# A change to a kernel

A Trainium2 kernel in Tile for eight cores. Each change is traced through the code before it is run; then its result is given, and at the end why.

## The inputs

From the reference program:

~~~python
kernel_name = 'mk_adaln_d1_jaxref_r4_85f897'
~~~

The reference program's inputs, by name, type and shape, before any split over the cores:

~~~text
L0_attn_x: bfloat16 [1, 2048, 1024]
L0_attn_Wq: bfloat16 [1024, 1024]
L0_attn_Wk: bfloat16 [1024, 256]
L0_attn_Wv: bfloat16 [1024, 256]
L0_attn_Wo: bfloat16 [1024, 1024]
L0_ffn_route_w: bfloat16 [8, 1024]
L0_ffn_A: bfloat16 [8, 16, 1024]
L0_ffn_Bw: bfloat16 [8, 1024, 16]
L0_c: bfloat16 [1, 1024]
L0_wmod: bfloat16 [1024, 6144]
~~~

## The kernel

This version passes the check below.

~~~python
from contextlib import ExitStack
import numpy as np
import concourse.bass as bass
from concourse import mybir
F32 = mybir.dt.float32
BF = mybir.dt.bfloat16
FP16 = mybir.dt.float16
U32 = mybir.dt.uint32
ACT = mybir.ActivationFunctionType
ALU = mybir.AluOpType
AX = mybir.AxisListType
ET = mybir.EngineType
PSUM = bass.MemoryType.PSUM
GROUPS = [list(range(8))]
MESH = ("core_a", "core_b", "hbm")
SCALE = 1.0 / float(np.sqrt(32.0))
STAND = 3.3 / (0.7978845608 * 32.0)
NC = 8
CT = 256
TK = 32
def input_shard_spec():
    return {
        "L0_attn_Wq": (None, MESH),
        "L0_attn_Wk": (None, MESH),
        "L0_attn_Wv": (None, MESH),
    }
def _tables():
    import ml_dtypes
    bf = ml_dtypes.bfloat16
    inv = (1.0 / 500000.0 ** (np.arange(0, 32, 2, dtype=np.float32) / 32)).astype(np.float32)
    fr = np.outer(np.arange(2048, dtype=np.float32), inv).astype(np.float32)
    c, s = np.cos(fr), np.sin(fr)
    cc = np.concatenate([c, c], 1).reshape(16, 128, 32).transpose(1, 0, 2)
    ss = np.concatenate([s, s], 1).reshape(16, 128, 32).transpose(1, 0, 2)
    rope = np.stack([cc, ss], 2).reshape(128, 16 * 2 * 32).astype(np.float16)
    eye = np.eye(128, dtype=np.float32)
    i = np.arange(128)
    pm = 0.25 * np.concatenate([i[:, None] // 4 == i[None, :] // 4, i[:, None] % 32 == i[None, :] % 32], 1)
    pm = np.ascontiguousarray(pm).astype(np.float32)
    cmask = np.where(i[None, :] <= i[:, None], 0.0, -3e38).astype(np.float32)
    iota = np.tile(np.arange(8, dtype=np.float32), (128, 1))
    f32c = np.ascontiguousarray(np.concatenate([eye, cmask, iota], 1)).astype(np.float32)
    km = np.where(i[None, :] < i[:, None], -1e30, 0.0)
    bfc = np.concatenate([km, eye], 1).astype(bf)
    return dict(rope=rope, pm=pm, f32c=f32c, bfc=bfc, eyeh=eye.astype(np.float16))
def kernel(tc, ins, outs):
    nc = tc.nc
    tb = {k: nc.inline_tensor(v, name="k_" + k) for k, v in _tables().items()}
    with ExitStack() as st:
        _body(tc, nc, ins, outs[0], tb, st)
def _after(tc, inst, dep):
    tc.add_manual_dep(inst.ins, dep.ins.name, mybir.DependencyInfo(
        mybir.DependencyClass.Sync, mybir.DependencyReason.DATA), reason="order")
def _body(tc, nc, ins, out, tb, st):
    x = ins["L0_attn_x"]
    cst = st.enter_context(tc.sbuf_pool(name="cst", bufs=1))
    big = st.enter_context(tc.sbuf_pool(name="big", bufs=1))
    wk = st.enter_context(tc.sbuf_pool(name="wk", bufs=3))
    ppool = st.enter_context(tc.sbuf_pool(name="pp", bufs=6))
    ps_s = st.enter_context(tc.tile_pool(name="ps_s", bufs=2, space=PSUM))
    ps_v = st.enter_context(tc.tile_pool(name="ps_v", bufs=1, space=PSUM))
    ps_m = st.enter_context(tc.tile_pool(name="ps_m", bufs=3, space=PSUM))
    def mm(shape, dt, name):
        return ps_m.tile(shape, dt, tag="mm", name=name)
    nc.scalar.preload_act_table_set("natural_log_exp_and_others")
    pid = nc.sync.partition_id()
    cb_ = cst.tile([128, 8], BF, name="c_in")
    nc.scalar.dma_start(out=cb_[:], in_=ins["L0_c"][0, :].rearrange("(p k) -> p k", k=8))
    wm = big.tile([128, 6, 8, 128], BF, name="wm")
    wmv = ins["L0_wmod"].rearrange("(p k) (m c) -> p k m c", k=8, m=6)
    def load_wm(m):
        return nc.sync.dma_start(out=wm[:, m], in_=wmv[:, :, m, bass.ds(pid * 128, 128)])
    xo = big.tile([128, NC, 256], BF, name="xo")
    xv = x[0].rearrange("(c s) (h d) -> h s c d", c=NC, h=4)
    xa = big.tile([128, NC, 256], BF, name="xa")
    xav = x[0].rearrange("(c r t) (h f) -> r (t h) c f", c=NC, r=8, h=4)
    nc.sync.dma_start(out=xa[:, 0, :], in_=xav[bass.ds(pid, 1), :, 0, :].rearrange("o p f -> (o p) f"))
    load_wm(1)
    load_wm(0)
    pmt = cst.tile([128, 2, 128], F32, name="pmt")
    nc.scalar.dma_start(out=pmt[:].rearrange("p a b -> p (a b)"), in_=tb["pm"][:, :])
    idh = cst.tile([128, 128], FP16, name="idh")
    nc.scalar.dma_start(out=idh[:], in_=tb["eyeh"][:, :])
    wqkv = big.tile([128, 8, 192], BF, name="wqkv")
    nc.sync.dma_start(out=wqkv[:, :, 0:128], in_=ins["L0_attn_Wq"].rearrange("(k p) n -> p k n", p=128))
    nc.sync.dma_start(out=wqkv[:, :, 128:160], in_=ins["L0_attn_Wk"].rearrange("(k p) n -> p k n", p=128))
    nc.sync.dma_start(out=wqkv[:, :, 160:192], in_=ins["L0_attn_Wv"].rearrange("(k p) n -> p k n", p=128))
    nc.sync.dma_start(out=xa[:, 1:NC, :], in_=xav[bass.ds(pid, 1), :, 1:NC, :].rearrange("o p c f -> (o p) c f"))
    rope = cst.tile([128, 16, 2, 32], FP16, name="rope")
    nc.sync.dma_start(out=rope[:].rearrange("p t a d -> p (t a d)"), in_=tb["rope"][:, :])
    fc = cst.tile([128, 264], F32, name="fc")
    nc.sync.dma_start(out=fc[:], in_=tb["f32c"][:, :])
    bfc = cst.tile([128, 256], BF, name="bfc")
    nc.sync.dma_start(out=bfc[:], in_=tb["bfc"][:, :])
    eyef, cmask, iota8 = fc[:, 0:128], fc[:, 128:256], fc[:, 256:264]
    kmask, idb = bfc[:, 0:128], bfc[:, 128:256]
    wo = big.tile([128, 8, 1024], BF, name="wo")
    an = big.tile([128, 1024], BF, name="an")
    rn = big.tile([8, 1024], BF, name="rn")
    bwn = big.tile([128, 8, 8, 16], BF, name="bwn")
    def late1(dep):
        for m in (2, 4, 3, 5):
            _after(tc, load_wm(m), dep)
        _after(tc, nc.sync.dma_start(out=an[:], in_=ins["L0_ffn_A"].rearrange("e r d -> (e r) d")), dep)
        _after(tc, nc.sync.dma_start(out=rn[:], in_=ins["L0_ffn_route_w"][:, :]), dep)
    def late2(dep):
        for h in range(4):
            _after(tc, nc.sync.dma_start(out=xo[32 * h:32 * h + 32, :, :], in_=xv[h, bass.ds(pid * TK, TK), :, :]), dep)
        wov = ins["L0_attn_Wo"].rearrange("(k p) n -> p k n", p=128)
        for k in range(0, 8, 2):
            _after(tc, nc.sync.dma_start(out=wo[:, k:k + 2], in_=wov[:, k:k + 2]), dep)
        _after(tc, nc.sync.dma_start(out=bwn[:], in_=ins["L0_ffn_Bw"].rearrange("e (j p) r -> p e j r", p=128)), dep)
    q4s = [big.tile([128, 2, 4, 64], FP16, name=f"q4_{c}") for c in range(NC)]
    k4s = [big.tile([128, 2, 2, 64], FP16, name=f"k4_{c}") for c in range(NC)]
    V = big.tile([128, 16, 33], BF, name="V")
    ones = cst.tile([128, 128], F32, name="ones")
    onesh = cst.tile([1, 128], FP16, name="onesh")
    half = cst.tile([128, 2], F32, name="half")
    Lst = cst.tile([128, NC, 8], F32, name="Lst")
    nc.gpsimd.memset(half[:, 0:1], -0.5)
    nc.gpsimd.memset(half[:, 1:2], 0.5)
    nc.gpsimd.memset(onesh[:], 1.0)
    nc.gpsimd.memset(V[:, :, 32:33], 1.0)
    nc.gpsimd.memset(ones[:], 1.0)
    def init_qk(c):
        nc.gpsimd.memset(q4s[c][:, :, :, 32:64], 0.0)
        nc.gpsimd.memset(k4s[c][:, :, :, 32:33], 1.0)
        nc.gpsimd.memset(k4s[c][:, :, :, 33:64], 0.0)
    kT2 = big.tile([128, 2, 2048], FP16, name="kT2")
    nc.vector.memset(kT2[64:128, 0, :], 0.0)
    nc.vector.memset(kT2[0:64, 1, :], 0.0)
    for c in range(2):
        init_qk(c)
    scs = cst.tile([128, 8, 3], BF, name="scs")
    def silu_c():
        cf = cst.tile([128, 8], F32, name="cf")
        nc.vector.tensor_copy(cf[:], cb_[:])
        ce = cst.tile([128, 8], F32, name="ce")
        nc.scalar.activation(ce[:], cf[:], ACT.Exp, scale=-1.0)
        nc.vector.tensor_scalar(ce[:], ce[:], 1.0, None, op0=ALU.add)
        nc.vector.reciprocal(ce[:], ce[:])
        nc.vector.tensor_tensor(cf[:], cf[:], ce[:], op=ALU.mult)
        res = cst.tile([128, 8], F32, name="res")
        nc.vector.tensor_copy(scs[:, :, 0], cf[:])
        nc.vector.tensor_tensor(res[:], cf[:], scs[:, :, 0], op=ALU.subtract)
        nc.vector.tensor_copy(scs[:, :, 1], res[:])
        nc.vector.tensor_tensor(res[:], res[:], scs[:, :, 1], op=ALU.subtract)
        nc.vector.tensor_copy(scs[:, :, 2], res[:])
    def mods(ms, tag):
        n = len(ms)
        pm = mm([128, n, 3], F32, "pm" + tag)
        for i, m in enumerate(ms):
            for k in range(8):
                nc.tensor.matmul(pm[:, i, :], lhsT=wm[:, m, k, :], rhs=scs[:, k, :],
                                 start=(k == 0), stop=(k == 7))
        mod1 = cst.tile([128, n], F32, name="mod1" + tag)
        nc.vector.tensor_reduce(mod1[:], pm[:], axis=AX.X, op=ALU.add)
        mod = cst.tile([128, 8, n], F32, name="mod" + tag)
        with tc.collective(replica_groups=GROUPS, shared_outs=[mod[:]], sems=1, stream="m" + tag) as cc:
            (recv,) = cc.sems
            inc = cc.remote_dma_broadcast_einops(mod[:], mod1[:], remote_sem=recv, repeat="R p f -> S p R f")
            cc.wait_inc(recv, inc, acquire=[mod[:]])
        return {m: mod[:, :, i] for i, m in enumerate(ms)}
    def ln_stats(srcs, tag, w):
        n = len(srcs)
        st6 = wk.tile([128, n, 6], F32, tag="st6" + tag, name="st6" + tag)
        mv = wk.tile([128, 2, n], F32, tag="mv" + tag, name="mv" + tag)
        for i, src in enumerate(srcs):
            nc.vector.bn_stats(st6[:, i, :], src)
            nc.vector.bn_aggr(mv[:, :, i], st6[:, i, :])
        return mv
    def ln_mean(mv, tag, w):
        n = mv.shape[2]
        pl = mm([128, 2, n], F32, "pl")
        nc.tensor.matmul(pl[:].rearrange("p a n -> p (a n)"), lhsT=pmt[:, w, :], rhs=mv[:].rearrange("p a n -> p (a n)"),
                         start=True, stop=True)
        ms = wk.tile([128, 2, n], F32, tag="ms" + tag, name="ms" + tag)
        nc.vector.tensor_copy(ms[:], pl[:])
        d = wk.tile([128, n], F32, tag="d" + tag, name="d" + tag)
        nc.vector.tensor_tensor(d[:], mv[:, 0, :], ms[:, 0, :], op=ALU.subtract)
        nc.vector.tensor_tensor(d[:], d[:], d[:], op=ALU.mult)
        return ms, d
    def ln_rstd(ms, d, tag, w):
        n = d.shape[1]
        pl2 = mm([128, n], F32, "pl2")
        nc.tensor.matmul(pl2[:], lhsT=pmt[:, w, :], rhs=d[:], start=True, stop=True)
        rs = wk.tile([128, n], F32, tag="rs" + tag, name="rs" + tag)
        nc.vector.scalar_tensor_tensor(rs[:], pl2[:], 1e-5, ms[:, 1, :], op0=ALU.add, op1=ALU.add)
        nc.gpsimd.tensor_tensor(rs[:], rs[:], half[:, 0:1].to_broadcast([128, n]), op=ALU.pow)
        return rs
    def xhat(src, ms, rs, i, tag):
        xh = wk.tile([128, 256], FP16, tag="xh" + tag, name="xh" + tag, bufs=4)
        nc.vector.tensor_scalar(xh[:], src, ms[:, 0, i:i + 1], rs[:, i:i + 1], op0=ALU.subtract, op1=ALU.mult)
        return xh
    def xh_transposed(xh, dst, order):
        pt = mm([128, 2, 128], FP16, "pth")
        for k in range(2):
            nc.tensor.transpose(pt[:, k, :], xh[:, k * 128:(k + 1) * 128], idh[:])
        nc.vector.tensor_copy(dst.rearrange("p (h k) t -> p k h t", h=4),
                              pt[:].rearrange("p k (%s) -> p k h t" % order, h=4))
    gathered = set()
    hTg = [big.tile([128, 8, 8, TK], FP16, name=f"hTg{c}") for c in range(NC)]
    def ln1(cs):
        t = "n%d" % len(cs)
        mv = ln_stats([xa[:, c, :] for c in cs], t, 0)
        yield 3
        ms, d = ln_mean(mv, t, 0)
        yield 2
        rs = ln_rstd(ms, d, t, 0)
        yield 2
        xhs = [xhat(xa[:, c, :], ms, rs, i, "1") for i, c in enumerate(cs)]
        yield 2
        for i, c in enumerate(cs):
            xh = xhs[i]
            hown = big.tile([128, 8, TK], FP16, name=f"hown{c}")
            xh_transposed(xh, hown[:], "t h")
            g = hTg[c]
            with tc.collective(replica_groups=GROUPS, shared_outs=[g[:]], sems=1, stream=f"h{c % 2}") as cc:
                (recv,) = cc.sems
                inc = cc.remote_dma_broadcast_einops(g[:], hown[:], remote_sem=recv, repeat="R p k t -> S p k R t")
                cc.wait_inc(recv, inc, acquire=[g[:]])
            gathered.add(c)
            yield 1
    P = {}
    def prep_post():
        M2 = mods((2, 4, 3, 5), "b")
        def gate(raw, name):
            sg = cst.tile([128, 8], F32, name=name + "_s")
            nc.vector.tensor_scalar(sg[:], raw, 0.0, 2.0, op0=ALU.is_ge, op1=ALU.mult)
            mg = cst.tile([128, 8], F32, name=name + "_m")
            nc.vector.tensor_scalar(mg[:], raw, -1.0, None, op0=ALU.mult)
            nc.vector.tensor_tensor(mg[:], mg[:], raw, op=ALU.max)
            nc.vector.tensor_scalar(mg[:], mg[:], 0.25, None, op0=ALU.max)
            nc.vector.tensor_scalar(sg[:], sg[:], -1.0, None, op0=ALU.add)
            nc.vector.tensor_tensor(mg[:], mg[:], sg[:], op=ALU.mult)
            return mg
        arr = big.tile([128, 8, 136], BF, name="arr")
        pa = mm([128, 8, 128], BF, "pa")
        for k in range(8):
            nc.tensor.transpose(pa[:, k, :], an[:, k * 128:(k + 1) * 128], idb)
        nc.vector.tensor_copy(arr[:, :, 0:128], pa[:])
        yield 1
        pr = mm([128, 8, 8], BF, "pr")
        for k in range(8):
            nc.tensor.transpose(pr[:, k, :], rn[:, k * 128:(k + 1) * 128], idb[0:8, 0:8])
        nc.vector.tensor_copy(arr[:, :, 128:136], pr[:])
        yield 2
        ga = gate(M2[2], "ga")
        gab = big.tile([128, 256], F32, name="gab")
        pg = mm([128, 256], F32, "pg")
        for h in range(4):
            dg = wk.tile([128, 2, 128], F32, tag="dg", name="dg")
            for k in range(2):
                nc.vector.tensor_scalar(dg[:, k, :], eyef, ga[:, h * 2 + k:h * 2 + k + 1], None, op0=ALU.mult)
            yield 2
            nc.tensor.matmul(pg[32 * h:32 * h + 32, :], lhsT=ones[:, 0:32], rhs=dg[:].rearrange("p a b -> p (a b)"),
                             start=True, stop=True, tile_position=(0, 32 * h), skip_group_check=True)
        nc.vector.tensor_copy(gab[:], pg[:])
        yield 1
        cb1 = cst.tile([128, 8], F32, name="cb1")
        nc.vector.tensor_scalar(cb1[:], M2[4], 1.0, None, op0=ALU.add)
        sbh = cst.tile([128, 8], FP16, name="sbh")
        nc.vector.tensor_copy(sbh[:], M2[3])
        ar = big.tile([128, 8, 144], FP16, name="ar")
        rf = wk.tile([128, 8, 8], F32, tag="rf", name="rf")
        nc.vector.tensor_tensor(rf[:], arr[:, :, 128:136], cb1[:].unsqueeze(2).to_broadcast([128, 8, 8]), op=ALU.mult)
        nc.vector.tensor_copy(ar[:, :, 128:136], rf[:])
        nc.vector.tensor_tensor(ar[:, :, 136:144], rf[:], ar[:, :, 128:136], op=ALU.subtract)
        for k in range(8):
            nc.vector.tensor_scalar(ar[:, k, 0:128], arr[:, k, 0:128], cb1[:, k:k + 1], None, op0=ALU.mult)
        yield 1
        pb_ = mm([1, 136], F32, "pbias")
        for k in range(8):
            nc.tensor.matmul(pb_[:], lhsT=sbh[:, k:k + 1], rhs=arr[:, k, :], start=(k == 0), stop=(k == 7))
        abf = cst.tile([1, 136], F32, name="abf")
        nc.vector.tensor_copy(abf[:], pb_[:])
        ab = cst.tile([1, 144], FP16, name="ab")
        nc.vector.tensor_copy(ab[:, 0:136], abf[:])
        nc.vector.tensor_tensor(ab[:, 136:144], abf[:, 128:136], ab[:, 128:136], op=ALU.subtract)
        yield 1
        gb = gate(M2[5], "gb")
        bwr = big.tile([128, 8, 8, 16], BF, name="bwr")
        for j in range(8):
            nc.vector.tensor_scalar(bwr[:, j], bwn[:, :, j, :], gb[:, j:j + 1], None, op0=ALU.mult)
        yield 2
        pb = mm([128, 8, 128], BF, "pb")
        for j in range(8):
            nc.tensor.transpose(pb[:, j, :], bwr[:, j].rearrange("p e r -> p (e r)"), idb)
        bwg = big.tile([128, 1024], BF, name="bwg")
        nc.vector.tensor_copy(bwg[:], pb[:].rearrange("p a b -> p (a b)"))
        P.update(gab=gab, ar=ar, ab=ab, bwg=bwg)
        yield 1
    qT = big.tile([128, 2, 2048], FP16, name="qT")
    wf = big.tile([128, 8, 192], FP16, name="wf")
    wb = cst.tile([1, 192], FP16, name="wb")
    kap = cst.tile([128, 1], F32, name="kap")
    def fold_wqkv(M):
        ca1 = cst.tile([128, 8], F32, name="ca1")
        nc.vector.tensor_scalar(ca1[:], M[1], 1.0, None, op0=ALU.add)
        sah = cst.tile([128, 8], FP16, name="sah")
        nc.vector.tensor_copy(sah[:], M[0])
        for k in range(8):
            nc.vector.tensor_scalar(wf[:, k, :], wqkv[:, k, :], ca1[:, k:k + 1], None, op0=ALU.mult)
        pb = mm([1, 192], F32, "pbq")
        for k in range(8):
            nc.tensor.matmul(pb[:], lhsT=sah[:, k:k + 1], rhs=wqkv[:, k, :], start=(k == 0), stop=(k == 7))
        nc.vector.tensor_copy(wb[:], pb[:])
    def stand_scale():
        sq = cst.tile([128, 8, 32], F32, name="sq")
        nc.vector.tensor_tensor(sq[:], wf[:, :, 128:160], wf[:, :, 128:160], op=ALU.mult)
        s1 = cst.tile([128, 1], F32, name="s1")
        nc.vector.tensor_reduce(s1[:], sq[:].rearrange("p a b -> p (a b)"), axis=AX.X, op=ALU.add)
        pk = mm([128, 1], F32, "pkap")
        nc.tensor.matmul(pk[:], lhsT=ones[:], rhs=s1[:], start=True, stop=True)
        nc.vector.tensor_copy(kap[:], pk[:])
        nc.gpsimd.tensor_tensor(kap[:], kap[:], half[:, 1:2], op=ALU.pow)
        nc.vector.tensor_scalar(kap[:], kap[:], -STAND, None, op0=ALU.mult)
    def exact_block0():
        q4, k4 = q4s[0], k4s[0]
        pt = mm([128, 3, 128], FP16, "pt0")
        for p in range(2):
            nc.tensor.transpose(pt[:, p, :], q4[:, 0, 2 * p:2 * p + 2, :].rearrange("p h d -> p (h d)"), idh[:])
        nc.tensor.transpose(pt[:, 2, :], k4[:, 0].rearrange("p j d -> p (j d)"), idh[:])
        qk0 = wk.tile([128, 3, 128], FP16, tag="qk0", name="qk0")
        nc.vector.tensor_copy(qk0[:], pt[:])
        yield 1
        mx = wk.tile([128, 2, 2], F32, tag="mx", name="mx")
        pdd = [mm([128, 2, 128], F32, "s00") for j in range(2)]
        for p in range(2):
            for j in range(2):
                nc.tensor.matmul(pdd[j][:, p, :], lhsT=qk0[64 * j:64 * j + 32, p, :],
                                 rhs=qk0[64 * j:64 * j + 32, 2, :], start=True, stop=True,
                                 tile_position=(64 * j, 0))
        for j in range(2):
            sm = wk.tile([128, 2, 128], F32, tag="sm", name="sm")
            nc.vector.tensor_tensor(sm[:], pdd[j][:], cmask.unsqueeze(1).to_broadcast([128, 2, 128]), op=ALU.add)
            nc.vector.tensor_reduce(mx[:, :, j], sm[:], axis=AX.X, op=ALU.max)
        nc.vector.tensor_scalar(q4[:, 0, :, 32], mx[:].rearrange("p a j -> p (a j)"), -1.0, None, op0=ALU.mult)
    first_mm = {}
    def qkv(c):
        q4, k4 = q4s[c], k4s[c]
        ps = mm([128, 2, 192], F32, "qkv")
        def rope_of(b0, n):
            bs = slice(b0, b0 + n)
            t0 = c * 2 + b0
            A = wk.tile([128, 2, 5, 32], FP16, tag="rA", name="rA")
            B = wk.tile([128, 2, 5, 32], FP16, tag="rB", name="rB")
            src = ps[:, bs, 0:160].rearrange("p b (h d) -> p b h d", d=32)
            nc.vector.tensor_tensor(A[:, bs], src, rope[:, t0:t0 + n, 0, :].unsqueeze(2).to_broadcast([128, n, 5, 32]), op=ALU.mult)
            nc.vector.tensor_tensor(B[:, bs], src, rope[:, t0:t0 + n, 1, :].unsqueeze(2).to_broadcast([128, n, 5, 32]), op=ALU.mult)
            nc.vector.tensor_tensor(q4[:, bs, :, 0:16], A[:, bs, 0:4, 0:16], B[:, bs, 0:4, 16:32], op=ALU.subtract)
            nc.vector.tensor_tensor(q4[:, bs, :, 16:32], A[:, bs, 0:4, 16:32], B[:, bs, 0:4, 0:16], op=ALU.add)
            def kb(t, lo):
                return t[:, bs, 4:5, lo:lo + 16].to_broadcast([128, n, 2, 16])
            nc.vector.tensor_tensor(k4[:, bs, :, 0:16], kb(A, 0), kb(B, 16), op=ALU.subtract)
            nc.vector.tensor_tensor(k4[:, bs, :, 16:32], kb(A, 16), kb(B, 0), op=ALU.add)
            nc.vector.tensor_copy(V[:, t0:t0 + n, 0:32], ps[:, bs, 160:192])
        def stand_of(b0, n):
            l1 = wk.tile([128, 2, 4], F32, tag="l1", name="l1")
            nc.vector.tensor_reduce(l1[:, b0:b0 + n], q4[:, b0:b0 + n, :, 0:32], axis=AX.X, op=ALU.add,
                                    apply_absolute_value=True)
            nc.vector.tensor_scalar(q4[:, b0:b0 + n, :, 32], l1[:, b0:b0 + n], kap[:, 0:1], None, op0=ALU.mult)
        for b in range(2):
            for k in range(8):
                i = nc.tensor.matmul(ps[:, b, :],
                                     lhsT=hTg[c][:, k, 4 * b:4 * b + 4, :].rearrange("p r t -> p (r t)"),
                                     rhs=wf[:, k, :], start=(k == 0), stop=False)
                if c not in first_mm:
                    first_mm[c] = i
                if k % 2 == 1 and k < 7:
                    yield 1
            nc.tensor.matmul(ps[:, b, :], lhsT=onesh[0:1, :], rhs=wb[:], start=False, stop=True)
            if c == 0:
                rope_of(b, 1)
                if b == 1:
                    stand_of(1, 1)
                    yield 2
                    yield from exact_block0()
            elif b == 1:
                rope_of(0, 2)
                stand_of(0, 2)
            yield 1
        yield 4
        pq = mm([128, 3, 256], FP16, "pq")
        for b in range(2):
            for p in range(2):
                nc.tensor.transpose(pq[:, p, b * 128:(b + 1) * 128],
                                    q4[:, b, 2 * p:2 * p + 2, :].rearrange("p h d -> p (h d)"), idh[:])
            nc.tensor.transpose(pq[:, 2, b * 128:(b + 1) * 128], k4[:, b].rearrange("p j d -> p (j d)"), idh[:])
        nc.vector.tensor_copy(kT2[0:64, 0, c * CT:(c + 1) * CT], pq[0:64, 2, :])
        nc.vector.tensor_copy(kT2[64:128, 1, c * CT:(c + 1) * CT], pq[64:128, 2, :])
        nc.vector.tensor_copy(qT[:, :, c * CT:(c + 1) * CT], pq[:, 0:2, :])
        yield 1
    ctx = {}
    cgs = {}
    def emit_S(stp):
        c, kb = stp["k"]
        off = max(0, kb - 2 * c) * 128
        s = ps_s.tile([128, 2, 2, CT], F32, tag="s", name="s")
        diag = kb >= 2 * c
        for j in range(2):
            if diag:
                nc.tensor.matmul(s[:, j, :, off:off + 128], lhsT=idb, rhs=kmask.unsqueeze(1).to_broadcast([128, 2, 128]),
                                 start=True, stop=False, skip_group_check=True)
            nc.tensor.matmul(s[:, j, :, off:], lhsT=kT2[:, j, kb * 128:(kb + 1) * 128],
                             rhs=qT[:, :, c * CT + off:(c + 1) * CT],
                             start=not diag, stop=True, skip_group_check=True)
        Pt = ppool.tile([128, 2, 2, CT], BF, tag="P", name="P")
        nc.scalar.activation(Pt[:, :, :, off:], s[:, :, :, off:], ACT.Exp, scale=SCALE)
        stp["P"] = Pt
    def emit_PV(stp):
        c, kb = stp["k"]
        if kb == 0:
            ctx[c] = ps_v.tile([128, 2, 2, 2, 33], F32, tag="pv", name="pv")
        pv = ctx[c]
        Pt = stp["P"]
        for j in range(2):
            for p in range(2):
                for b in range(max(0, kb - 2 * c), 2):
                    nc.tensor.matmul(pv[:, j, p, b, :], lhsT=Pt[:, j, p, b * 128:(b + 1) * 128], rhs=V[:, kb, :],
                                     start=(kb == 0 and j == 0 and b == 0 and p == 0), stop=(kb == 2 * c + b),
                                     skip_group_check=True)
        if kb < 2 * c + 1:
            return
        ctxn = wk.tile([128, 2, 2, 2, 32], BF, tag="ctxn", name="ctxn")
        L = Lst[:, c, :].rearrange("p (j q b) -> p j q b", j=2, q=2)
        nc.vector.tensor_copy(L, pv[:, :, :, :, 32])
        rc = wk.tile([128, 2, 2, 2], F32, tag="rc", name="rc")
        nc.vector.reciprocal(rc[:], L)
        for j in range(2):
            nc.vector.tensor_tensor(ctxn[:, :, :, j, :].rearrange("t b p d -> t p b d"), pv[:, j, :, :, 0:32],
                                    rc[:, j].unsqueeze(3).to_broadcast([128, 2, 2, 32]), op=ALU.mult)
        ctx[c] = ctxn
    def send_ctx(c):
        ctxn = ctx[c]
        pc = mm([128, CT], BF, "pc")
        for b in range(2):
            nc.tensor.transpose(pc[:, b * 128:(b + 1) * 128], ctxn[:, b].rearrange("p a b d -> p (a b d)"), idb)
        ctxT = wk.tile([128, 8, TK], BF, tag="ctxT", name="ctxT")
        nc.vector.tensor_copy(ctxT[:].rearrange("p s t -> p (s t)"), pc[:])
        cg = big.tile([128, 8, TK], BF, name=f"cg{c}")
        with tc.collective(replica_groups=GROUPS, shared_outs=[cg[:]], sems=1, stream=f"a{c % 2}") as cc:
            (recv,) = cc.sems
            inc = cc.remote_dma_broadcast_einops(cg[:], ctxT[:], remote_sem=recv, rearrange="R p S t -> S p R t")
            cc.wait_inc(recv, inc, acquire=[cg[:]])
        cgs[c] = cg
    def post(c):
        cg = cgs[c]
        gab, ar, ab, bwg = P["gab"], P["ar"], P["ab"], P["bwg"]
        w = mm([128, 256], F32, "w")
        for r in range(8):
            for n in range(4):
                nc.tensor.matmul(w[32 * n:32 * n + 32, :], lhsT=cg[:, r, :], rhs=wo[:, r, n * 256:(n + 1) * 256],
                                 start=(r == 0), stop=(r == 7), tile_position=(0, 32 * n), skip_group_check=True)
            if r == 3:
                yield 1
        x1 = wk.tile([128, 256], F32, tag="x1", name="x1")
        nc.vector.tensor_tensor(x1[:], w[:], gab[:], op=ALU.mult)
        nc.vector.tensor_tensor(x1[:], x1[:], xo[:, c, :], op=ALU.add)
        mv = ln_stats([x1[:]], "2", 1)
        yield 3
        ms, d = ln_mean(mv, "2", 1)
        yield 2
        rs = ln_rstd(ms, d, "2", 1)
        xh = xhat(x1[:], ms, rs, 0, "2")
        yield 3
        h2 = wk.tile([128, 8, TK], FP16, tag="h2", name="h2")
        xh_transposed(xh, h2[:], "h t")
        yield 2
        pr = mm([TK, 144], F32, "pr2")
        for k in range(8):
            nc.tensor.matmul(pr[:], lhsT=h2[:, k, :], rhs=ar[:, k, :], start=(k == 0), stop=False)
        nc.tensor.matmul(pr[:], lhsT=onesh[0:1, 0:TK], rhs=ab[:], start=False, stop=True)
        lg = wk.tile([TK, 16], F32, tag="lg", name="lg")
        nc.vector.tensor_copy(lg[:], pr[:, 128:144])
        nc.vector.tensor_tensor(lg[:, 0:8], lg[:, 0:8], lg[:, 8:16], op=ALU.add)
        m8 = wk.tile([TK, 8], F32, tag="m8", name="m8")
        nc.vector.max(m8[:], lg[:, 0:8])
        i8 = wk.tile([TK, 8], U32, tag="i8", name="i8")
        nc.vector.max_index(i8[:], m8[:], lg[:, 0:8])
        ix = wk.tile([TK, 1], F32, tag="ix", name="ix")
        nc.vector.tensor_copy(ix[:], i8[:, 0:1])
        rw = wk.tile([TK, 8], F32, tag="rw", name="rw")
        nc.vector.tensor_scalar(rw[:], iota8[0:TK], ix[:, 0:1], m8[:, 0:1], op0=ALU.is_equal, op1=ALU.mult)
        wh = wk.tile([TK, 8, 16], BF, tag="wh", name="wh")
        nc.vector.tensor_tensor(wh[:], pr[:, 0:128].rearrange("p (e r) -> p e r", r=16),
                                rw[:].unsqueeze(2).to_broadcast([TK, 8, 16]), op=ALU.mult)
        yield 4
        pw = mm([128, TK], BF, "pw")
        nc.tensor.transpose(pw[:], wh[:].rearrange("p e r -> p (e r)"), idb[0:TK, 0:TK])
        whT = wk.tile([128, TK], BF, tag="whT", name="whT")
        nc.vector.tensor_copy(whT[:], pw[:])
        yield 2
        po = mm([128, 256], F32, "po")
        for n in range(4):
            nc.tensor.matmul(po[32 * n:32 * n + 32, :], lhsT=whT[:], rhs=bwg[:, n * 256:(n + 1) * 256],
                             start=True, stop=True, tile_position=(0, 32 * n), skip_group_check=True)
        x2 = wk.tile([128, 256], BF, tag="x2", name="x2")
        nc.vector.tensor_tensor(x2[:], po[:], x1[:], op=ALU.add)
        og = big.tile([128, 8, 256], BF, name=f"og{c % 4}", tag=f"og{c % 4}")
        with tc.collective(replica_groups=GROUPS, shared_outs=[og[:]], sems=1, stream=f"o{c % 2}") as cc:
            (recv,) = cc.sems
            inc = cc.remote_dma_broadcast_einops(og[:], x2[:], remote_sem=recv, repeat="R p f -> S p R f")
            cc.wait_inc(recv, inc, acquire=[og[:]])
        for h in range(4):
            eng = nc.scalar if (c == NC - 1 and h % 2) else nc.sync
            eng.dma_start(out=out[0, c * CT:(c + 1) * CT, h * 256:(h + 1) * 256].rearrange("(r t) d -> t r d", t=TK),
                          in_=og[32 * h:32 * h + 32])
        yield 1
    def run(*gens):
        for g in gens:
            for _ in g:
                pass
    l0 = ln1([0])
    next(l0)
    silu_c()
    next(l0)
    next(l0)
    next(l0)
    M1 = mods((0, 1), "a")
    run(l0)
    fold_wqkv(M1)
    stand_scale()
    for c in range(2, NC):
        init_qk(c)
    junk = ps_v.tile([128, 512], F32, tag="pv", name="junk")
    for _ in range(10):
        nc.tensor.matmul(junk[:], lhsT=idh[:], rhs=wf[:, 0:2, :].rearrange("p a b -> p (a b)"), start=True, stop=True)             if False else nc.tensor.matmul(junk[:, 0:384], lhsT=idb, rhs=wqkv[:, 0:2, :].rearrange("p a b -> p (a b)"),
                                           start=True, stop=True)
    steps = [dict(k=(c, kb)) for c in range(NC) for kb in range(2 * c + 2)]
    tasks = [("l1", lambda: ln1([1, 2, 3])), ("q0", lambda: qkv(0)), ("q1", lambda: qkv(1)),
             ("l4", lambda: ln1([4, 5, 6, 7])), ("q2", lambda: qkv(2)), ("q3", lambda: qkv(3)),
             ("pp", prep_post), ("q4", lambda: qkv(4)), ("p0", lambda: post(0)), ("q5", lambda: qkv(5)),
             ("p1", lambda: post(1)), ("p2", lambda: post(2)), ("q6", lambda: qkv(6)), ("p3", lambda: post(3)),
             ("q7", lambda: qkv(7)), ("p4", lambda: post(4)), ("p5", lambda: post(5)), ("p6", lambda: post(6))]
    sent = {}
    done = set()
    active = []
    LA = 2
    pe = [0.0]
    mm0 = nc.tensor.matmul
    def startable(name, i):
        if name[0] == "q":
            return int(name[1:]) in gathered
        if name[0] == "p" and name != "pp":
            return "pp" in done and sent.get(int(name[1:]), 10 ** 6) + 4 <= i
        return True
    def cost():
        return 0
    def advance(a, i):
        try:
            a[2] = i + next(a[1])
        except StopIteration:
            active.remove(a)
            done.add(a[0])
    def fill(i, budget):
        n = 0
        while n < budget:
            k = 0
            while k < len(tasks) and len(active) < 3:
                if startable(tasks[k][0], i):
                    nm, f = tasks.pop(k)
                    active.append([nm, f(), i])
                else:
                    k += 1
                    if k > 2:
                        break
            a = next((a for a in active if a[2] <= i), None)
            if a is None:
                return
            advance(a, i)
            n += 1
    def force(name):
        if name[0] == "q" and int(name[1:]) not in gathered:
            force("l1" if int(name[1:]) < 4 else "l4")
        while name not in done:
            a = next((a for a in active if a[0] == name), None)
            if a is None:
                k = next(k for k, t in enumerate(tasks) if t[0] == name)
                nm, f = tasks.pop(k)
                a = [nm, f(), 0]
                active.append(a)
            advance(a, 0)
    for i in range(-14, 0):
        fill(i, 2)
    late1(first_mm[0])
    emitted = 0
    for i, s in enumerate(steps):
        c = s["k"][0]
        while emitted < min(len(steps), i + 1 + LA):
            force("q%d" % steps[emitted]["k"][0])
            if steps[emitted]["k"] == (3, 0):
                late2(first_mm[3])
            emit_S(steps[emitted])
            emitted += 1
        fill(i, 2)
        emit_PV(s)
        if i + 1 == len(steps) or steps[i + 1]["k"][0] != c:
            send_ctx(c)
            sent[c] = i
    while active or tasks:
        force((active[0][0] if active else tasks[0][0]))
    run(post(NC - 1))
~~~

## The check

Each version is built for the chip and then run in the instruction-level simulator with its race detector on. The run must end, and the outputs must be finite and agree with the reference within bounds. A version can fail by a data race, a semaphore race, a deadlock, NaN or inf, wrong values, a read of memory that it has not written, or a refusal by the build. The simulator fills memory that was never written with NaN and refuses most reads of bytes that still belong to an earlier tile. Tile gives a tile its slot at its first write; tiles of one tag take their slots in the order in which the code first writes them, while other ready work may be reordered; a deadlock over slots is found when the kernel is built.

## Change 1, to the kernel above

~~~diff
--- before.py
+++ after.py
@@ -62,6 +62,13 @@
     ps_m = st.enter_context(tc.tile_pool(name="ps_m", bufs=3, space=PSUM))
     def mm(shape, dt, name):
         return ps_m.tile(shape, dt, tag="mm", name=name)
+    hold = [0]
+    def take():
+        while hold[0] >= 2:
+            yield -1
+        hold[0] += 1
+    def free():
+        hold[0] -= 1
     nc.scalar.preload_act_table_set("natural_log_exp_and_others")
     pid = nc.sync.partition_id()
     cb_ = cst.tile([128, 8], BF, name="c_in")
@@ -189,7 +196,7 @@
         nc.gpsimd.tensor_tensor(rs[:], rs[:], half[:, 0:1].to_broadcast([128, n]), op=ALU.pow)
         return rs
     def xhat(src, ms, rs, i, tag):
-        xh = wk.tile([128, 256], FP16, tag="xh" + tag, name="xh" + tag, bufs=4)
+        xh = wk.tile([128, 256], FP16, tag="xh" + tag, name="xh" + tag, bufs=8 if tag == "1" else 2)
         nc.vector.tensor_scalar(xh[:], src, ms[:, 0, i:i + 1], rs[:, i:i + 1], op0=ALU.subtract, op1=ALU.mult)
         return xh
     def xh_transposed(xh, dst, order):
@@ -247,6 +254,7 @@
         yield 2
         ga = gate(M2[2], "ga")
         gab = big.tile([128, 256], F32, name="gab")
+        yield from take()
         pg = mm([128, 256], F32, "pg")
         for h in range(4):
             dg = wk.tile([128, 2, 128], F32, tag="dg", name="dg")
@@ -256,6 +264,7 @@
             nc.tensor.matmul(pg[32 * h:32 * h + 32, :], lhsT=ones[:, 0:32], rhs=dg[:].rearrange("p a b -> p (a b)"),
                              start=True, stop=True, tile_position=(0, 32 * h), skip_group_check=True)
         nc.vector.tensor_copy(gab[:], pg[:])
+        free()
         yield 1
         cb1 = cst.tile([128, 8], F32, name="cb1")
         nc.vector.tensor_scalar(cb1[:], M2[4], 1.0, None, op0=ALU.add)
@@ -339,6 +348,7 @@
     first_mm = {}
     def qkv(c):
         q4, k4 = q4s[c], k4s[c]
+        yield from take()
         ps = mm([128, 2, 192], F32, "qkv")
         def rope_of(b0, n):
             bs = slice(b0, b0 + n)
@@ -374,11 +384,15 @@
                 rope_of(b, 1)
                 if b == 1:
                     stand_of(1, 1)
+                    free()
                     yield 2
                     yield from exact_block0()
+                    hold[0] += 1
             elif b == 1:
                 rope_of(0, 2)
                 stand_of(0, 2)
+            if b == 1:
+                free()
             yield 1
         yield 4
         pq = mm([128, 3, 256], FP16, "pq")
@@ -447,6 +461,7 @@
     def post(c):
         cg = cgs[c]
         gab, ar, ab, bwg = P["gab"], P["ar"], P["ab"], P["bwg"]
+        yield from take()
         w = mm([128, 256], F32, "w")
         for r in range(8):
             for n in range(4):
@@ -456,6 +471,7 @@
                 yield 1
         x1 = wk.tile([128, 256], F32, tag="x1", name="x1")
         nc.vector.tensor_tensor(x1[:], w[:], gab[:], op=ALU.mult)
+        free()
         nc.vector.tensor_tensor(x1[:], x1[:], xo[:, c, :], op=ALU.add)
         mv = ln_stats([x1[:]], "2", 1)
         yield 3
@@ -511,6 +527,7 @@
         for g in gens:
             for _ in g:
                 pass
+    st.enter_context(tc.manual_schedule(engines={ET.PE, ET.Activation, ET.DVE, ET.Pool, ET.SP}))
     l0 = ln1([0])
     next(l0)
     silu_c()
@@ -549,7 +566,9 @@
         return 0
     def advance(a, i):
         try:
-            a[2] = i + next(a[1])
+            d = next(a[1])
+            a[2] = i + abs(d)
+            return d
         except StopIteration:
             active.remove(a)
             done.add(a[0])
@@ -568,8 +587,8 @@
             a = next((a for a in active if a[2] <= i), None)
             if a is None:
                 return
-            advance(a, i)
-            n += 1
+            if advance(a, i) != -1:
+                n += 1
     def force(name):
         if name[0] == "q" and int(name[1:]) not in gathered:
             force("l1" if int(name[1:]) < 4 else "l4")
@@ -580,7 +599,10 @@
                 nm, f = tasks.pop(k)
                 a = [nm, f(), 0]
                 active.append(a)
-            advance(a, 0)
+            if advance(a, 0) == -1:
+                for o in list(active):
+                    if o is not a:
+                        advance(o, 0)
     for i in range(-14, 0):
         fill(i, 2)
     late1(first_mm[0])
~~~

### Trace

1. The hunks in order.
 - `hold`, `take`, `free`: a Python counter capping holders of tag "mm" (ps_m, 3 PSUM banks).
 - `xhat`: tag "xh1" goes from 4 to 8 slots, "xh2" from 4 to 2 (512 bytes each).
 - `prep_post`: a take before `pg`, a free after its copy to `gab`.
 - `qkv`: a take before `ps`, a free after the last read; for c=0 a free before `exact_block0` and `hold[0] += 1` after it.
 - `post`: a take before `w`, a free after the multiply into `x1`.
 - `tc.manual_schedule(engines=...)` over five engines, entered before `l0 = ln1([0])`.
 - `advance` returns the yielded value; -1 costs no budget in `fill`, and in `force` it advances the other generators.

2. Space. The xh tags go from 8 to 10 slots, which adds 1 KiB per partition. The large buffers (`hTg` 32 KiB, `wo` and `og` 16 KiB each, `wm` 12 KiB, and the rest) come to roughly 140 KiB, with pp at 12 KiB and wk a few tens of KiB. The Trainium skill's SBUF page gives about 208 KiB usable. PSUM is unchanged: 4 + 1 + 3 = 8 banks.

3. The question raised by a fixed order. If instructions keep the written order on each engine, data dependencies always point backwards. The only forward wait is a slot: a first write that needs the release of a tile whose last reader is written later. So for each tag the live tiles at each first write must be at most bufs. The body of `manual_schedule` is not printed; written order is taken from its name and use.

4. Tag "mm", bufs 3. Tiles alive across a yield are `ps`, `w` and `pg`, all now under `take`. `pl`, `pl2`, `pth`, `pm`, `pa`, `pr`, `pb`, `pbias`, `pq`, `pr2`, `pw`, `po`, `pc` and `pt0` are written and read inside one advance. With hold at most 2, each finds the third slot. `pdd` alone needs two at once, so hold must be at most 1 there.

5. The run-up, by hand. At i=-14 `l1` and `q0` start; `q1` needs chunk 1 gathered, so `l4` takes the third place. `q0` advances at -14, -13, -12, -11, -10, -9, -8, and at -7 finishes b=1 and calls `free()`, giving hold 0. At -5 it emits `pt0`; at -4 it emits both `pdd`. `q1` starts only at -2, when `l1` ends. So hold is 0 at `pdd`, and two of three banks suffice. The later `hold[0] += 1` and the `if b == 1: free()` have no yield between them, so the count nets to zero. The last read of `ps` for c=0 is in `rope_of(1, 1)`, before that first free.

6. "xh1", bufs 8: `l1` writes three at -7, `l4` writes four at -6, while `l1` transposes from -5. Seven are live, and the single one of `l0` is already consumed. This closes; four slots would not have held them in written order.

7. The middle. At i=0 `force("q1")` runs q1 to its end; q2 and q3 start. At i=3 both hold. At i=4 q2 is forced done, q4 starts, and `pp` emits `mods` and `pa` with one holder. At i=6 q3 and q4 hold. At i=7 `pp` reaches its take with hold 2 and yields -1: its time becomes 8, the budget is not spent, q4 advances. No endless loop arises, since `abs(-1)` moves the due time to i+1. At i=10 `force("q3")` frees one, `late2` is issued, and `pp` takes. q5 is refused at 11 and takes at 13, after q4 frees. At i=18 `force("q4")` emits `pq` with `pg` and q5's `ps` live: exactly three. `pp` frees at 18.

8. Could `force` spin on -1 for ever? That needs a forced generator blocked by holders that never move. The forced ones (q0 to q7) already hold, find hold below 2 or are past their `free()`; q6 is forced at i=40 with hold 0. The -1 branch would move the others anyway. No hang here.

9. "xh2", now only 2 slots, with up to three posts active. `pp` ends at 24; p0 and p1 start then, p2 at 27. p0 writes its xh at 30, p1 at 31, p2 is due at 33. At 33 the list order puts p0 first: its `xh_transposed` is emitted, then p2's `xhat`. The live set is p1 and p2, and p2's DVE write waits only on TensorE transposes already written. Later: p3 writes at 50 and reads at 53, p4 54 to 57, p5 60 to 63, and p6 follows about 69. Never three.

10. Other three-slot tags. `wh`: p0 at 35, p1 at 36, p2 at 38; p0's `pw` at 39. Three, full but not over. `x1`: p0 to p2 live, p0's released at 41, p3's written at 45. `mv2`, `ms2`, `rs2`: at most one per active post. `dg`: one live at each write. `rA`, `rB`, `l1`, `ctxn`, `ctxT`: no further reader is written after the next first write.

11. ps_s and ps_v. The lookahead writes S(i+2) before PV(i), but the exp of S(i) is already written, so two slots suffice. P tiles live: three of six. `pv` of chunk c+1 is first written after the copies out of chunk c; `junk` has no reader.

12. Reads before writes, in the new emission order. `wm[2..5]`, `an`, `rn` are loaded by `late1` after i=-1 and read from i=4. `xo`, `wo`, `bwn` are loaded at i=10, while `bwr` reads `bwn` at 21 and p0 reads `wo` at 24. `cgs[0]` exists from i=1.

13. Collectives and DMA queues. Every core writes the same order, each send before its wait; `og0` is rewritten by p4 long after p0's output DMAs are written. SP in order waits on `og` only after all late loads are issued. How the collective places its waits is not printed.

14. PSUM banks: `pdd[0]` and `pdd[1]` sit in separate tiles, one for each row tile; `w` writes distinct quadrants. No arithmetic, operand or shape changes.

15. Weighing. The riskiest places are `xh2` at i=33 and the two `pdd` tiles. The first closes by p0's transpose being written just ahead of p2's `xhat`, the second by `free()` before `yield from exact_block0()` with no other holder. Remaining doubt is in the unseen body of `manual_schedule`; a slot deadlock would be the likeliest failure. The forecast is a pass.

Verdict before the run: it passes the check (chance of passing: 80 in 100).

### Result

The version passed the check.

## Why change 1 passed

A near version deadlocked:

~~~text
concourse.bass_interp.DeadlockException: Deadlock detected!
Tile xh1_415 (needed by I-416, InstTensorScalarPtr from kernel.py::193) is waiting for a slot of tag 'xh1' (without tag= or offset=, a tile's tag is its name) of pool 'wk' (bufs=4); all of that tag's slots are held by xh1_392, xh1_409, xh1_411, xh1_413.
If the tiles on a line above must be live at the same time, raise bufs= for their tag or give some of them another tag.
Core 0, ins I-421, InstTensorCopy from kernel.py::199 deadlocked waiting for instruction I-416, InstTensorScalarPtr from kernel.py::193 to start in instruction I-421
[cut]
~~~

From that version to this one (the hunks that bear on the fault; 10 others are left out):

~~~diff
--- before.py
+++ after.py
@@ -190,5 +197,5 @@
         return rs
     def xhat(src, ms, rs, i, tag):
-        xh = wk.tile([128, 256], FP16, tag="xh" + tag, name="xh" + tag, bufs=4)
+        xh = wk.tile([128, 256], FP16, tag="xh" + tag, name="xh" + tag, bufs=8 if tag == "1" else 2)
         nc.vector.tensor_scalar(xh[:], src, ms[:, 0, i:i + 1], rs[:, i:i + 1], op0=ALU.subtract, op1=ALU.mult)
         return xh
~~~

The place most likely to break is tag `xh1` once `manual_schedule` is entered. By the loops, `ln1([1, 2, 3])` writes three `xh` tiles at i=-7, and `ln1([4, 5, 6, 7])` writes four at i=-6. The first transpose of these comes at i=-5. In written order all seven are therefore written before any is read, so seven slots are surely enough, and `bufs=8 if tag == "1" else 2` gives eight.

The near version had `bufs=4`. Its message names the failure: xh1_415, needed by I-416, waits while xh1_392, 409, 411 and 413 hold all four slots. By the spacing of the ids, 392 is likely the last tile of the three-chunk call, and 409 to 415 are the four-chunk call's.

PE could likely free the two earlier tiles with the transposes at i=-5 and -4. It then meets the `pdd` matmuls, which need `qk0`. That copy, like I-421, the DVE copy of `xh_transposed`, stands behind I-416. The transposes of 392 come after `pdd`, so nothing moves.

The deciding rule is in the message: all slots of the tag are held, so tiles that must be live at the same time need more `bufs` or another tag for some of them. The kernel at the top had four slots too, but no `manual_schedule`, so ready work could be reordered.

On a chip. No chip run of this version is shown, and a pass in the simulator leaves that open.

The trace in hindsight. The forecast holds, and step 6 decided it. It counts "three at -7, four at -6" and "Seven are live"; the loop recounts to the same, and the near run shows four slots fail.

Step 3's "must be at most bufs" is too strict: it is enough but not needed, since readers on another engine may run while the writer waits. The near run, with four slots, still gave xh1_411 and xh1_413 theirs and stuck only at xh1_415. Step 8's "q0 to q7" leaves out the last loop, which forces the posts still active, p5 and p6 by the recount; both have called `free()` by then, so its conclusion stands. 

Step 3 rested on the unprinted body of `manual_schedule`, taking written order from its name. The message supports this: I-421 waits for I-416 to start. Step 13 left open how collectives place waits; `cc.wait_inc` by default executes nothing, and later accesses to the acquired buffers wait.

Step 9's two `xh2` slots are settled by the build, where a deadlock over slots would have been found. Whether the cap on tag "mm" is needed is not run.

To carry over. When a change fixes the issue order of the engines, recount for each tag how many tiles are first written before the earliest one's last reader is written. Slot counts that served under a reordering schedule may be too few.
